# A change to a kernel

A Trainium2 kernel in raw Bass. Each change is traced through the code before it is run; then its result is given, and at the end why.

## The inputs

From the reference program:

~~~python
kernel_name = 'mk_gnn_resnorm_d1_gnn_r32_ce6c53'
~~~

The reference program's inputs, by name, type and shape:

~~~text
x: float32 [3125, 128]
src: int32 [53125]
dst: int32 [53125]
edge_attr_64: float32 [53125, 64]
L0_gnn_u: float32 [1, 4]
L0_gnn_W1: float32 [192, 128]
L0_gnn_b1: float32 [128]
L0_gnn_g1: float32 [128]
L0_gnn_be1: float32 [128]
L0_gnn_W2: float32 [256, 256]
L0_gnn_b2: float32 [256]
L0_gnn_g2: float32 [256]
L0_gnn_be2: float32 [256]
L0_gnn_Wl: float32 [256, 128]
L0_gnn_bl: float32 [128]
~~~

## The kernel

This version passes the check below. Parts that the changes do not touch are left out, as marked.

~~~python
from contextlib import ExitStack
import concourse.bass as bass
from concourse import mybir
F32 = mybir.dt.float32
BF16 = mybir.dt.bfloat16
I32 = mybir.dt.int32
ALU = mybir.AluOpType
ACT = mybir.ActivationFunctionType
AX_X = mybir.AxisListType.X
P = 128
EPS = 1e-5
TINY = 1e-20
TILES = 4
GROUP = TILES * P
U = 4
KEEP = 3
WIN = 64
BEYOND = 64
WIDE = 256
EARLY = 3
QUAD = 32
def gnn_kernel(nc, E, x, xt, src, dst, dst_rows, ea, W1, b1, g1, be1, W2, b2, g2, be2, Wl, bl, out):
    N, F = x.shape
    NI, FE = ea.shape[0], ea.shape[1] // 2
    H2 = W2.shape[1] // P
    NT = 25
    PN = N // NT
    NG = NI * U
    assert F == P and FE * 2 == P and NT * PN == N and H2 == 2
    assert (NG - 1) * GROUP < E <= NG * GROUP
    YROWS = 25 * P
    NB = (N + WIDE) // WIDE
    NAGG = NB * WIDE
    assert NAGG >= N + WIN and NI % 2 == 0
    CH = 4 * PN
    CHUNKS = [(c, min(CH, N - c)) for c in range(0, N, CH)]
    NC = len(CHUNKS)
    DVE_MEAN = 2
    DVE_RELU = 4
    DVE_NORM = [0, 0, 0, 0, 2, 2, 1]
    BATCH = [(t, min(4, NT - t)) for t in range(0, NT, 4)]
    XLOADS = [BATCH[0:1], BATCH[1:2], BATCH[2:4], BATCH[4:]]
    YSAVES = [BATCH[0:2], BATCH[2:4], BATCH[4:6], BATCH[6:]]
    ytab = nc.dram_tensor("ytab", (YROWS, F), F32, kind="Internal").ap()
    h2x_dram = nc.dram_tensor("h2x_dram", (P, H2, N), F32, kind="Internal").ap()
    spill = nc.dram_tensor("spill", (NI, P, TILES * F), F32, kind="Internal").ap()
    rc_dram = nc.dram_tensor("rc_dram", (N,), F32, kind="Internal").ap()
    hot_dram = nc.dram_tensor("hot_dram", (NI, P, U * TILES * WIN), BF16, kind="Internal").ap()
    ctx = ExitStack()
    with ctx:
        def sb(name, shape, dt=F32):
            return ctx.enter_context(nc.sbuf_tensor(name, shape, dt))
        def pb(name, shape):
            return ctx.enter_context(nc.psum_tensor(name, shape, F32))
        def sem(name):
            return ctx.enter_context(nc.semaphore(name))
        GF = TILES * F
# ... lines 58 to 71 left out
        agg = sb("agg", [P, NAGG])
# ... lines 73 to 78 left out
        w1e = sb("w1e", [P, 2, F])
        iota = sb("iota", [P, WIN])
# ... lines 81 to 87 left out
        RCN = NI // 2 - 5
        XTP = NT // RCN
        RCP = 5
        RCW = N // RCP
        CUTS = [(0, PN // 16 * 16), (PN // 16 * 16, PN)]
        NODEIN = 16 * ((H2 + len(CUTS)) * (RCN + 1) + 3 + 3 * H2)
        TAB = 16 * (len(CUTS) * len(YSAVES) + 1)
# ... lines 95 to 97 left out
        giota = hotb[:, :, :].rearrange("p q w -> p (q w)").bitcast(F32)
        at = NI * KEEP * GF
        def tail(n):
            nonlocal at
            at -= n
            return res[:, at:at + n]
        xt0 = tail(N)
        ysb = tail(NT * F)
        dsti = tail(TILES * NG)
        drow = tail(GROUP)
        drowb = tail(P)
        drowf = tail(GROUP)
        rowst = tail(4)
        lows = tail(NG)[0:1, :]
# ... lines 112 to 116 left out
        def head(n):
            nonlocal near
            near += n
            return res[:, near - n:near]
# ... lines 121 to 138 left out
        XP = 10
        XW = XP * NT
        XN = PN // XP
        XLAST = (PN - XN * XP) * NT
        w2x = agg[:, 0:H2 * P]
        h2x = agg[:, 3 * GF:3 * GF + H2 * XW]
        xgt = [agg[:, (1 + k) * GF:(2 + k) * GF] for k in range(2)]
        assert H2 * XW <= 512 and XLAST and XN % 2 == 0 and XN + 1 <= (NI * KEEP * GF - N) // (KEEP * GF) - 1
        psT = [pb(f"psT{i}", [P, 512]) for i in range(2)]
        psH = [pb(f"psH{i}", [P, GF]) for i in range(2)]
        psC = [pb(f"psC{i}", [P, GF]) for i in range(2)]
        psS = pb("psS", [P, 512])
        psX = pb("psX", [P, 512])
        psA = [psH[0], psH[1], psC[0], psC[1]]
        psP = [psH[0], psH[1], psT[0], psC[1]]
        gram = psT[0][:, F:2 * F]
        negu = psX[:, 0:F].unsqueeze(1).broadcast_to([P, TILES, F])
        COLS = [(k, min(512, NAGG - k)) for k in range(0, NAGG, 512)]
        psK = [psT[1], psC[0], psH[0]]
        assert NG <= P and WIN * U <= 512
        BANK = [psT[0], psT[1], psS] + psA
        s_x = [sem(f"x_loaded{k}") for k in range(len(XLOADS))]
        s_w1x = sem("w1x_loaded")
        s_w = sem("w_loaded")
        s_rows = sem("dst_loaded")
        s_src = sem("src_loaded")
        s_cols = sem("cols_loaded")
        s_ident = sem("ident_ready")
        s_pool = sem("pool_chain")
        s_wsgn = sem("w1_signed")
        s_dv = sem("dve_chain")
        s_rowf = sem("rows_as_float")
        s_rowt = sem("rows_turned")
# ... lines 172 to 182 left out
        gathered = [[sem(f"gathered{p}_{i}") for i in range(U)] for p in range(2)]
# ... lines 184 to 186 left out
        h_ready = sem("h_ready")
# ... lines 188 to 253 left out
        def c(i, n=1):
            return col[:, i:i + n]
        def resg(i, q):
            return res[:, bass.ds((i * KEEP + q) * GF, GF)]
        def slot(i, par, q):
            return resg(i, q) if q < KEEP else away[par]
        def tiles(g):
            return g.rearrange("p (j f) -> p j f", j=TILES)
        def first(i, q, back_by):
            return isinstance(i, int) and U * i + q < back_by
        def normalise(act, b, zv, zov):
            t0, n = BATCH[b]
            act.wait_ge(s_ln, b + 1)
            for t in range(t0, t0 + n - DVE_NORM[b]):
                act.activation(zov[:, t, :], zv[:, t, :], ACT.Identity, bias=nm3[0:PN, t:t + 1],
                               scale=rs3[0:PN, t:t + 1]).then_inc(s_zo, 1)
        def counts_out(q):
            q.dma_start(cntc[0:PN, :], cnt[0:1, 0:N]).then_inc(s_cc, 16)
        def counts_to_dram(q):
            q.wait_ge(s_rc, 2)
            q.dma_start(rc_dram.rearrange("(p t) -> p t", t=NT), cntc[0:PN, :]).then_inc(s_rcd, 16)
        def counts_back(q, k):
            if k == 0:
                q.wait_ge(s_rcd, 16)
                q.wait_ge(agg_set, 2)
            cut = slice(k * RCW, (k + 1) * RCW)
            q.dma_start(cnt[:, cut], rc_dram[cut].partition_broadcast(P)).then_inc(s_rcb, 16)
        def invert_counts(dve):
            dve.wait_ge(s_cc, 16)
            dve.tensor_scalar(cntc[0:PN, :], cntc[0:PN, :], 1.0, None, ALU.max).then_inc(s_rc, 1)
            dve.wait_ge(s_rc, 1)
            dve.reciprocal(cntc[0:PN, :], cntc[0:PN, :]).then_inc(s_rc, 1)
        def general(dve, resg):
# ... lines 287 to 295 left out
            dve.tensor_tensor(loc[:, :, :], loc[:, :, :],
                              psT[0][:, 0:NG].unsqueeze(1).broadcast_to([P, TILES, NG]), ALU.add).then_inc(g_iota, 1)
            with dve.Fori(0, NI) as i:
                for q in range(U):
# ... lines 300 to 306 left out
                    with dve.Fori(0, NB) as b:
# ... lines 308 to 312 left out
                        dve.wait_ge(g_hot, NB * g + b + 1)
                        dve.tensor_scalar(now, now, float(WIDE), None, ALU.add).then_inc(g_iota, 1)
                        dve.wait_ge(g_summed, NB * g + b + 1)
                        a = agg[:, bass.ds(b * WIDE, WIDE)]
                        n = cnt[:, bass.ds(b * WIDE, WIDE)]
                        dve.tensor_tensor(a, a, psH[0][:, 0:WIDE], ALU.add)
                        dve.tensor_tensor(n, n, psH[1][:, 0:WIDE], ALU.add).then_inc(g_added, 1)
                        dve.wait_ge(g_added, NB * g + b + 1)
            none = res[:, NI * KEEP * GF - NAGG:NI * KEEP * GF]
            dve.tensor_scalar(none, cnt[:, :], 0.0, None, ALU.is_equal).then_inc(g_added, 1)
            dve.wait_ge(g_added, NB * NG + 1)
            dve.sem_inc(s_masked, 1)
# ... lines 325 to 331 left out
        def _(sp):
# ... lines 333 to 338 left out
            sp.wait_ge(s_w, 1)
            sp.dma_start(w1e[0:FE, 0, :], W1[F:F + FE, :]).then_inc(s_cols, 16)
            sp.dma_start(w1e[FE:P, 1, :], W1[F:F + FE, :]).then_inc(s_cols, 16)
            sp.dma_start(w2x, W2[0:F, :]).then_inc(s_cols, 16)
            for k, v in ((C_G, g1), (C_BE, be1), (C_B1, b1)):
                sp.dma_start(c(k), v.rearrange("(p a) -> p a", a=1)).then_inc(s_cols, 16)
            sp.wait_ge(s_zr, 1)
            sp.dma_start(ytab[N:YROWS, :], zeros[0:YROWS - N, :]).then_inc(s_tab, 16)
            def load_ea(i, half):
                if not first(i, 0, U):
                    sp.wait_ge(prod_ready, U * (i - 1) + 2 * half + 2)
                at = slice(half * 4 * P, (half + 1) * 4 * P)
                sp.dma_start(eat[:, at], ea[bass.ds(i, 1), :, at].rearrange("i p e -> (i p) e")
                             ).then_inc(ea_loaded[half], 16)
            def spill_out(i, par):
                sp.wait_ge(h_ready, U * i + U)
                sp.dma_start(spill[bass.ds(i, 1), :, :].rearrange("a p f -> (a p) f"), away[par]).then_inc(spilled[par], 16)
            for half in range(2):
                load_ea(0, half)
# ... lines 358 to 366 left out
            for k, v in enumerate((g2, be2, b2)):
                for h in range(H2):
                    sp.dma_start(k2[:, 2 * k + h:2 * k + h + 1],
                                 v[h * P:(h + 1) * P].rearrange("(p a) -> p a", a=1)).then_inc(s_nodein, 16)
            for half in range(2):
                load_ea(1, half)
            with sp.Fori(0, NI // 2 - 1) as k:
                for par in range(2):
                    i = 2 * k + par
                    load_ea(i + 2, 0)
                    spill_out(i, par)
                    load_ea(i + 2, 1)
            spill_out(NI - 2, 0)
            sp.wait_ge(s_wide, 1)
            wide = sp.value_load(rowi[0:1, 0:1], min_val=0, max_val=N)
            def load_hot(i, par):
                sp.dma_start((hotb, hotb2)[par][:, :, :].rearrange("p q w -> p (q w)"),
                             hot_dram[bass.ds(i, 1), :, :].rearrange("a p w -> (a p) w")
                             ).then_inc(hot_back[par], 16)
            def load_back(i):
                sp.wait_ge(m_ready, U * i + 1)
                sp.sem_inc(slot_passed, 1)
                sp.wait_ge(reload, 16 * (i + 1))
                sp.sem_inc(slot_passed, 1)
                sp.dma_start(resg(i, 0), spill[bass.ds(i + 1, 1), :, :].rearrange("a p f -> (a p) f")
                             ).then_inc(reload, 16)
            h2v = h2.rearrange("p (h t c) -> p h t c", h=H2, t=NT)
            xnv2 = xn[0:PN, :].rearrange("p (t f) -> p t f", t=NT)
            def load_nodes(k, half):
                for h in range(H2 if half == 0 else 0):
                    sp.dma_start(h2v[:, h, bass.ds(k * XTP, XTP), :],
                                 h2x_dram[:, h, bass.ds(k * XTP * PN, XTP * PN)].rearrange("p (t c) -> p t c", c=PN)
                                 ).then_inc(s_nodein, 16)
                if half == 1:
                    for a, b in CUTS:
                        sp.dma_start(xnv2[a:b, bass.ds(k * XTP, XTP), :],
                                     x[bass.ds(k * XTP * PN, XTP * PN), :].rearrange("(t p) f -> p t f", p=PN)[a:b]
                                     ).then_inc(s_nodein, 16)
            def load_rest():
                for h in range(H2):
                    sp.dma_start(h2v[:, h, RCN * XTP:NT, :],
                                 h2x_dram[:, h, RCN * XTP * PN:N].rearrange("p (t c) -> p t c", c=PN)
                                 ).then_inc(s_nodein, 16)
                for a, b in CUTS:
                    sp.dma_start(xnv2[a:b, RCN * XTP:NT, :],
                                 x[RCN * XTP * PN:N, :].rearrange("(t p) f -> p t f", p=PN)[a:b]).then_inc(s_nodein, 16)
            def load_weights():
                sp.dma_start(w2, W2[F:2 * F, :]).then_inc(s_nodein, 16)
                sp.dma_start(wl.rearrange("p (k c) -> p k c", k=H2), Wl.rearrange("(k p) c -> p k c", k=H2)
                             ).then_inc(s_nodein, 16)
                sp.dma_start(blr[0:PN, :], bl.partition_broadcast(PN)).then_inc(s_nodein, 16)
            sp.wait_ge(spilled[0], 8 * NI)
            sp.wait_ge(hot_saved, 16 * NI)
# ... lines 420 to 425 left out
            with sp.If(wide < WIN):
                load_back(0)
                sp.wait_ge(cnt_whole, len(COLS))
                counts_out(sp)
                def load_step(i, par):
                    sp.wait_ge(hotf_ready, U * (i - 1))
                    sp.sem_inc(slot_passed, 1)
                    load_hot(i, par)
                    load_back(i - 1)
# ... lines 435 to 468 left out
            for b, (t, n) in enumerate(BATCH):
# ... lines 470 to 473 left out
                for c0, c1 in CUTS:
                    sp.dma_start(ov[c0:c1, t:t + n, :], zov[c0:c1, t:t + n, :]).then_inc(s_out, 16)
            sp.wait_ge(s_out, 16 * len(CUTS) * len(BATCH))
        @block.gpsimd
        def _(pool):
            pool.memset(ident[:, :], 0.0).then_inc(s_pool, 1)
            pool.wait_ge(s_pool, 1)
            pool.affine_select(out=ident[:, :], in_=ident[:, :], compare_op=ALU.not_equal, fill=1.0, base=0,
                               pattern=[[-1, P]], channel_multiplier=1).then_inc(s_ident, 1)
            pool.memset(zeros, 0.0).then_inc(s_zr, 1)
            pool.iota(iota[:, :], [[1, WIN]], base=0, channel_multiplier=0,
                      allow_small_or_imprecise_dtypes=True)
            pool.memset(onesb[:, :], 1.0)
            pool.memset(onesf, 1.0).then_inc(s_onesf, 1)
            pool.memset(ones[:, :], 1.0)
            pool.memset(epsc[:, :], EPS)
            pool.drain().then_inc(s_set, 1)
            def gather_x(q):
                rows = slot(0, 0, q)
                for j in range(TILES):
                    pool.indirect_dma_start(
                        rows[:, j * F:(j + 1) * F], None, x,
                        bass.IndirectOffsetOnAxis(ap=srci[:, j, q:q + 1], axis=0)
                    ).then_inc(x_gathered[q], 16)
            def gather(i, q):
                g = U * i + q
                if i >= 2:
                    pool.wait_ge(h_ready, g - 2 * U + 1)
                if q == KEEP and i >= 2:
                    pool.wait_ge(spilled[i % 2], 16 * (i // 2))
                    pool.wait_ge(sq_summed, g - 2 * U + 1)
                if (i + 1) * KEEP * GF > NI * KEEP * GF - N and q == 0:
                    pool.wait_ge(x_ps, XN + 1)
                rows = res[:, (i * KEEP + q) * GF:(i * KEEP + q + 1) * GF] if q < KEEP else away[i % 2]
                for j in range(TILES):
                    pool.indirect_dma_start(
                        rows[:, j * F:(j + 1) * F], None, ytab,
                        bass.IndirectOffsetOnAxis(ap=srci[:, j, g:g + 1], axis=0)
                    ).then_inc(gathered[i % 2][q], 16)
            pool.wait_ge(s_src, 16)
            for q in range(EARLY):
                if q == EARLY - 1:
                    pool.wait_ge(s_yps, len(BATCH))
                gather_x(q)
            pool.wait_ge(s_tab, TAB)
# ... lines 519 to 522 left out
            def add_window(i, q):
                g = U * i + q
                base = nc.values_load(basei[0:1, bass.ds(g, 1)], engines=(mybir.EngineType.Pool,), min_val=0,
                                      max_val=N, skip_runtime_bounds_check_because="dst holds node numbers")
                pool.wait_ge(wsum_ready, g + 1)
                if not first(i, q, 1):
                    pool.wait_ge(agg_added, g)
                w = agg[:, bass.ds(base, WIN)]
                pool.tensor_tensor(w, w, wsum[:, q, :], ALU.add).then_inc(agg_added, 1)
            pool.wait_ge(s_wide, 1)
            wide = pool.value_load(rowi[0:1, 0:1], min_val=0, max_val=N)
# ... lines 534 to 550 left out
        def _(pe):
            pe.wait_ge(s_ident, 1)
            def spread_bases():
                pe.wait_ge(s_rowf, 2)
                pe.matmul(psT[0][:, 0:NG], drowb[0:NG, :], ident[0:NG, 0:NG], start=True, stop=True)
                pe.transpose(psT[1][0:1, 0:NG], rowst[0:NG, 2:3], ident[0:NG, 0:NG]).then_inc(s_rowt, 1)
            xtv = xt0.rearrange("f (t p) -> f t p", t=NT)
            LISTS = len(BATCH) - 1
# ... lines 559 to 567 left out
                    last = pe.matmul(psH[b % 2][0:PN, t * F:(t + 1) * F], xtv[:, t0 + t, :], w1x[:, :],
                                     start=True, stop=True)
                last.then_inc(s_yps, 1)
            pe.wait_ge(s_idx, 1)
            pe.wait_ge(s_set, 1)
            pe.wait_ge(s_wsgn, 2)
            def product(i, q):
                g = U * i + q
                if q % 2 == 0:
                    pe.wait_ge(ea_loaded[q // 2], 16 * (i + 1))
                pe.wait_ge(h_ready, g - U + 1)
                for b in range(2):
                    last = pe.matmul(psP[q][:, b * 2 * F:(b + 1) * 2 * F], ea_cols(q, b),
                                     w1e[:, :, :].rearrange("p a f -> p (a f)"), start=True, stop=True)
                last.then_inc(prod_ready, 1)
            def ea_cols(q, b):
                at = (q * 2 + b) * P
                return eat[:, at:at + P]
            def turn_first(q):
                if q < EARLY:
                    pe.wait_ge(x_gathered[q], 64)
                    if q >= 2:
                        pe.wait_ge(xg_copied, q - 1)
                    for j in range(TILES):
                        last = pe.transpose(psC[q % 2][:, j * P:(j + 1) * P], slot(0, 0, q)[:, j * F:(j + 1) * F],
                                            ident[:, :])
                    last.then_inc(xg_turned, 1)
            def product_first(q):
                if q % 2 == 0:
                    pe.wait_ge(ea_loaded[q // 2], 16)
                if q == 0:
                    pe.wait_ge(s_ysb, len(BATCH))
                if q == 2:
                    pe.wait_ge(s_idx, 1)
                for b in range(2):
                    last = pe.matmul(psP[q][:, b * 2 * F:(b + 1) * 2 * F], ea_cols(q, b),
                                     w1e[:, :, :].rearrange("p a f -> p (a f)"), start=(b == 0), stop=(q >= EARLY and b == 1))
                if q < EARLY:
                    pe.wait_ge(xg_copied, q + 1)
                    for j in range(TILES):
                        last = pe.matmul(psP[q][:, j * F:(j + 1) * F], xgt[q % 2][:, j * P:(j + 1) * P], w1x[:, :],
                                         start=False, stop=(j == TILES - 1))
                last.then_inc(prod_ready, 1)
            def counts(i):
                pe.wait_ge(hotb_ready, U * (i + 1))
                if not (isinstance(i, int) and i == 0):
                    pe.wait_ge(cnt_placed, i)
                for j in range(TILES):
                    last = pe.matmul(psC[0][:, 0:U * WIN].rearrange("p (q w) -> p q w", q=U), onesb[:, :],
                                     hotb[:, :, j * WIN:(j + 1) * WIN], start=(j == 0), stop=(j == TILES - 1))
                last.then_inc(cnt_ps, 1)
            def x_product(k, n):
                if not (isinstance(k, int) and k == 0):
                    pe.wait_ge(x_out, H2 * k)
                for h in range(H2):
                    last = pe.matmul(psT[1][:, h * XW:h * XW + n * NT].rearrange("o (p t) -> o p t", t=NT), w2x[:, h * P:(h + 1) * P],
                                     xtv[:, :, bass.ds(k * XP, n)].rearrange("f t p -> f p t"), start=True, stop=True)
                last.then_inc(x_ps, 1)
            def edge_step(i):
                for q in range(U):
                    product(i, q)
                counts(i)
            turn_first(0)
            for q in range(U):
                if q < U - 1:
                    turn_first(q + 1)
                product_first(q)
            counts(0)
            x_product(0, XP)
            edge_step(1)
            with pe.Fori(2, XN + 1) as i:
                x_product(i - 1, XP)
                edge_step(i)
            x_product(XN, PN - XN * XP)
            with pe.Fori(XN + 1, NI) as i:
                edge_step(i)
            pe.wait_ge(cnt_placed, NI)
            pe.wait_ge(s_onesf, 1)
            pe.wait_ge(x_out, H2 * (XN + 1))
            pe.wait_ge(h_ready, NG - U + 1)
            for n, (c0, cw) in enumerate(COLS):
                if n >= len(psK):
                    pe.wait_ge(cnt_whole, n - len(psK) + 1)
                pe.matmul(psK[n % len(psK)][:, 0:cw], onesf, cnt[:, c0:c0 + cw], start=True, stop=True
                          ).then_inc(cnt_summed, 1)
            for k in range(2):
                pe.wait_ge(s_folded, k + 1)
                pe.matmul(psT[0][:, k:k + 1], folded[k], ones[:, :], start=(k == 0), stop=False)
            pe.wait_ge(h_ready, NG)
            for j in range(TILES):
                h = away[1][:, j * F:(j + 1) * F]
# ... lines 659 to 661 left out
            pe.wait_ge(s_uin, 1)
            pe.matmul(psX[:, 0:F], onesf, work[:, 3, 0:F], start=True, stop=True).then_inc(s_ups, 1)
            pe.wait_ge(s_wide, 1)
            wide = pe.value_load(rowi[0:1, 0:1], min_val=0, max_val=N)
            def window_sum(i, q):
                g = U * i + q
                pe.wait_ge(m_ready, g + 1)
                pe.wait_ge(hotf_ready, g + 1)
                if not first(i, q, 4):
                    pe.wait_ge(wsum_ready, g - 3)
                for j in range(TILES):
                    n = min(WIN + BEYOND, (TILES - j) * WIN)
                    last = pe.matmul(psA[q][:, 0:n], mx[:, q, j * F:(j + 1) * F], hotf[:, q, j * WIN:j * WIN + n],
                                     start=(j == 0), stop=(j == TILES - 1))
                last.then_inc(summed, 1)
            pe.wait_ge(cnt_whole, len(COLS))
            with pe.If(wide < WIN):
                for q in range(U):
# ... lines 680 to 683 left out
            with pe.Else():
                pe.wait_ge(g_base, 1)
                pe.matmul(psT[0][:, 0:NG], work[0:1, 3, F:2 * F], work[0:1, 2, 0:NG], start=True,
                          stop=True).then_inc(g_base, 1)
                with pe.Fori(0, NG) as g:
                    with pe.Fori(0, NB) as b:
# ... lines 690 to 704 left out
            for k, (n, h) in enumerate(prods):
# ... lines 706 to 710 left out
                if k >= len(BANK):
                    pe.wait_ge(s_h2, k - len(BANK) + 1)
                pe.matmul(BANK[k % len(BANK)][:, 0:cw], w2[:, h * P:(h + 1) * P], agg[:, c0:c0 + cw], start=True,
                          stop=True).then_inc(s_h2ps, 1)
            def bias(b):
                for t in range(BATCH[b][1]):
                    pe.matmul(BANK[b][0:PN, t * F:(t + 1) * F], ident[0:PN, 0:PN], blr[0:PN, :], start=(t == 0),
                              stop=False)
            pe.wait_ge(s_h2, len(prods))
            pe.wait_ge(s_nodein, NODEIN)
            for b in range(4):
                bias(b)
            assert len(BATCH) <= len(BANK)
            for b, (t0, n) in enumerate(BATCH):
                pe.wait_ge(s_h2r, b + 1 if b < DVE_RELU else H2 * (b + 1) - DVE_RELU)
                pe.wait_ge(s_h2rd, min(b + 1, DVE_RELU))
                for t in range(n):
# ... lines 728 to 736 left out
        def _(act):
            act.dma_start(gbc, g1.partition_broadcast(P)).then_inc(s_w1x, 16)
            act.dma_start(srci[:, :, :], src).then_inc(s_src, 16)
            act.dma_start(w1x[:, :], W1[0:F, :]).then_inc(s_w1x, 16)
            act.dma_start(drow[0:NG, :].bitcast(I32), dst_rows).then_inc(s_rows, 16)
            act.dma_start(dsti.bitcast(I32).rearrange("p (j g) -> p j g", j=TILES), dst).then_inc(s_rows, 16)
            for b, (t, n) in enumerate(BATCH):
                act.wait_ge(s_yps, b + 1)
                act.activation(ysb[0:PN, t * F:(t + n) * F], psH[b % 2][0:PN, 0:n * F], ACT.Copy).then_inc(s_ysb, 1)
            def x_rows_out(q):
                act.wait_ge(xg_turned, q + 1)
                if q >= 2:
                    act.wait_ge(prod_ready, q - 1)
                act.activation(xgt[q % 2], psC[q % 2][:, :], ACT.Copy).then_inc(xg_copied, 1)
            def squares(i, q):
                g = U * i + q
                act.wait_ge(h_ready, g + 1)
                if not first(i, q, U):
                    act.wait_ge(sq_summed, g if q == 0 else g - U + 1)
                act.activation(sq[q], resg(i, q), ACT.Square).then_inc(sq_ready, 1)
            def hot_out(i):
                act.wait_ge(hotb_ready, U * i + U)
                act.dma_start(hot_dram[bass.ds(i, 1), :, :].rearrange("a p w -> (a p) w"),
                              hotb[:, :, :].rearrange("p q w -> p (q w)")).then_inc(hot_saved, 16)
            def x_product_out(k, n):
                act.wait_ge(x_ps, k + 1)
                if not (isinstance(k, int) and k == 0):
                    act.wait_ge(x_saved, 16 * k)
                for h in range(H2):
                    act.activation(h2x[:, h * XW:h * XW + n * NT], psT[1][:, h * XW:h * XW + n * NT], ACT.Copy).then_inc(x_out, 1)
                act.wait_ge(x_out, H2 * (k + 1))
                act.dma_start(h2x_dram[:, :, bass.ds(k * XW, n * NT)],
                              h2x.rearrange("p (h c) -> p h c", h=H2)[:, :, 0:n * NT]).then_inc(x_saved, 16)
            def whole_counts(n):
                c0, cw = COLS[n]
                act.wait_ge(cnt_summed, n + 1)
                act.activation(cnt[:, c0:c0 + cw], psK[n % len(psK)][:, 0:cw], ACT.Copy).then_inc(cnt_whole, 1)
            def edge_step(i, k=None, n=XP):
                for q in range(KEEP):
                    if isinstance(i, int) and i == 0 and q + 1 < EARLY:
                        x_rows_out(q + 1)
                    squares(i, q)
                    if q == 0 and k is not None:
                        x_product_out(k, n)
                hot_out(i)
# ... lines 782 to 800 left out
            def mark_edgeless(half):
                if half == 0:
                    act.wait_ge(cnt_whole, len(COLS))
                    act.wait_ge(x_saved, 16 * (XN + 1))
                cut = slice(half * NAGG // 2, (half + 1) * NAGG // 2)
                act.activation(agg[:, cut], cnt[:, cut], ACT.Relu, bias=ones[:, :], scale=-1.0).then_inc(agg_set, 1)
# ... lines 807 to 813 left out
            def hot_rows(i, q, par, uses):
                g = U * i + q
                if q == 0:
                    act.wait_ge(hot_back[par], 16 * uses)
                if not first(i, q, 4):
                    act.wait_ge(summed, g - 3)
                act.activation(hotf[:, q, :], (hotb, hotb2)[par][:, q, :], ACT.Copy).then_inc(hotf_ready, 1)
            def window_out(i, q):
                g = U * i + q
                act.wait_ge(summed, g + 1)
                if not first(i, q, 4):
                    act.wait_ge(agg_added, g - 3)
                act.activation(wsum[:, q, :], psA[q][:, 0:WIN], ACT.Copy).then_inc(wsum_ready, 1)
            def spread_step(i, par, uses):
                for q in range(U):
                    hot_rows(i, q, par, uses)
                    if q >= 2:
                        window_out(i, q - 2)
                    elif not (isinstance(i, int) and i == 0):
                        window_out(i - 1, q + 2)
# ... lines 834 to 857 left out
            def relu(n):
                c0, cw = CHUNKS[n]
                for h in range(H2 if n >= DVE_RELU else 1):
                    act.activation(h2r[:, h * N + c0:h * N + c0 + cw], h2[:, h * N + c0:h * N + c0 + cw], ACT.Relu,
                                   bias=colh[:, 12 + h:13 + h], scale=colh[:, 10 + h:11 + h]).then_inc(s_h2r, 1)
# ... lines 863 to 872 left out
        def _(dve):
            chain = [0]
            def link(ins):
                chain[0] += 1
                ins.then_inc(s_dv, 1)
                dve.wait_ge(s_dv, chain[0])
            dve.memset(w1e[:, :, :], 0.0).then_inc(s_w, 1)
            dve.memset(cnt[:, :], 0.0)
            dve.wait_ge(s_w1x, 32)
# ... lines 882 to 888 left out
            link(dve.tensor_reduce(rowst[0:NG, 1:2], drowf[0:NG, :], AX_X, ALU.max))
            dve.tensor_copy(drowb[0:NG, :], rowst[0:NG, 0:1].broadcast_to([NG, P])).then_inc(s_rowf, 1)
            dve.tensor_tensor(rowst[0:NG, 2:3], rowst[0:NG, 1:2], rowst[0:NG, 0:1], ALU.subtract).then_inc(s_rowf, 1)
            dve.wait_ge(s_cols, 16 * 6)
# ... lines 893 to 916 left out
            def onehot_b(i, q):
                g = U * i + q
                if q == 0 and not first(i, 0, U):
                    dve.wait_ge(cnt_ps, i)
                    dve.wait_ge(hot_saved, 16 * i)
                dve.tensor_tensor(hotb[:, q, :].rearrange("p (j w) -> p j w", j=TILES),
                                  iota[:, :].unsqueeze(1).broadcast_to([P, TILES, WIN]),
                                  loc[:, :, bass.ds(g, 1)].broadcast_to([P, TILES, WIN]), ALU.is_equal).then_inc(hotb_ready, 1)
            def make_h(i, par, nth, q):
                g = U * i + q
                dve.wait_ge(prod_ready, g + 1)
                if isinstance(i, int) and i == 0 and q < EARLY:
                    dve.tensor_copy(slot(i, par, q), psP[q][:, :]).then_inc(h_ready, 1)
                    return
                dve.wait_ge(gathered[par][q], 64 * (nth - 1) if par == 0 and q < EARLY else 64 * nth)
                dve.tensor_tensor(slot(i, par, q), psP[q][:, :], slot(i, par, q), ALU.add).then_inc(h_ready, 1)
            def sum_h(i, par, q):
                g = U * i + q
                dve.wait_ge(h_ready, g + 1)
                if not first(i, q, 1):
                    dve.wait_ge(h_summed, g)
                dve.tensor_tensor(psS[:, :], slot(i, par, q), psS[:, :], ALU.add).then_inc(h_summed, 1)
            def sum_sq(i, par, q):
                g = U * i + q
                if q < KEEP:
                    dve.wait_ge(sq_ready, KEEP * i + q + 1)
                    s = sq[q]
                else:
                    s = sq[0]
                    dve.wait_ge(sq_summed, g)
                    dve.tensor_tensor(s, slot(i, par, q), slot(i, par, q), ALU.mult).then_inc(sq_own, 1)
                    dve.wait_ge(sq_own, i + 1)
                if q < KEEP and not first(i, q, 1):
                    dve.wait_ge(sq_summed, g)
                dve.tensor_tensor(psX[:, :], s, psX[:, :], ALU.add).then_inc(sq_summed, 1)
            def fold(k, ps):
                dve.tensor_reduce(folded[k], ps[:, :].rearrange("p (j f) -> p f j", j=TILES), AX_X, ALU.add
                                  ).then_inc(s_folded, 1)
            def place_counts(i):
                bases = [nc.values_load(basei[0:1, bass.ds(U * i + q, 1)], engines=(mybir.EngineType.DVE,),
                                        min_val=0, max_val=N,
                                        skip_runtime_bounds_check_because="dst holds node numbers") for q in range(U)]
                dve.wait_ge(cnt_ps, i + 1)
                if not (isinstance(i, int) and i == 0):
                    dve.wait_ge(cnt_placed, i)
                for q in range(U):
                    r = QUAD * q
                    last = dve.tensor_copy(cnt[r:r + 1, bass.ds(bases[q], WIN)],
                                           psC[0][r:r + 1, q * WIN:(q + 1) * WIN])
                last.then_inc(cnt_placed, 1)
            def edge_step(i, par, nth):
                for q in range(U):
                    make_h(i, par, nth, q)
                    if q < U - 1:
                        onehot_b(i, q + 1)
                    else:
                        onehot_b(i + 1, 0)
                    sum_h(i, par, q)
                    if q == U - 1:
                        place_counts(i)
                    sum_sq(i, par, q)
            def last_step(i, par, nth):
                for q in range(U):
                    make_h(i, par, nth, q)
                    if q == U - 1:
                        break
                    for k in range(1, U if q == 0 else 0):
                        onehot_b(i, k)
                    sum_h(i, par, q)
                    if q == 0:
                        place_counts(i)
                    if q == U - 2:
                        dve.wait_ge(h_summed, NG - 1)
                        fold(0, psS)
                    sum_sq(i, par, q)
                    if q == U - 2:
                        dve.wait_ge(sq_summed, NG - 1)
                        fold(1, psX)
            dve.wait_ge(s_set, 1)
            dve.wait_ge(s_idx, 1)
            onehot_b(0, 0)
            edge_step(0, 0, 1)
            edge_step(1, 1, 1)
            with dve.Fori(1, NI // 2 - 1) as k:
                for par in range(2):
                    edge_step(2 * k + par, par, k + 1)
            edge_step(NI - 2, 0, NI // 2)
            last_step(NI - 1, 1, NI // 2)
            def bn(ins):
                bnc[0] += 1
                ins.then_inc(s_bn1, 1)
                dve.wait_ge(s_bn1, bnc[0])
            bnc = [0]
# ... lines 1010 to 1028 left out
            def maxes(i, q):
                g = U * i + q
                if not first(i, q, 4):
                    dve.wait_ge(summed, g - 3)
                if q < KEEP:
                    hin = resg(i, q)
                else:
                    dve.wait_ge(reload, 16 * (i + 1))
                    hin = back if isinstance(i, int) and i == 0 else resg(i - 1, 0)
                dve.tensor_tensor(tiles(mx[:, q, :]), tiles(hin), negu, ALU.max).then_inc(m_ready, 1)
            def sum_step(i):
                for q in range(U):
                    maxes(i, q)
# ... lines 1042 to 1046 left out
            with dve.If(wide < WIN):
                sum_step(0)
                dve.wait_ge(agg_set, 2)
                dve.tensor_scalar(agg[:, :], agg[:, :], c(C_U), -1.0, ALU.mult, ALU.mult).then_inc(agg_set, 1)
                sum_step(1)
                invert_counts(dve)
# ... lines 1053 to 1064 left out
            for n, (c0, cw) in enumerate(CHUNKS):
                for h in range(H2):
                    k = H2 * n + h
                    dve.wait_ge(s_h2ps, k + 1)
                    hc = h2[:, h * N + c0:h * N + c0 + cw]
                    dve.tensor_tensor(hc, BANK[k % len(BANK)][:, 0:cw], hc, ALU.add).then_inc(s_h2, 1)
                dve.wait_ge(s_h2, H2 * n + 1)
                dve.bn_stats(bsv[:, n, :], h2[:, c0:c0 + cw]).then_inc(s_h2st, 1)
# ... lines 1073 to 1081 left out
            def b2n(ins):
                bn2[0] += 1
                ins.then_inc(s_bn2, 1)
                dve.wait_ge(s_bn2, bn2[0])
# ... lines 1086 to 1114 left out
            def out_relu(b):
                t0, n = BATCH[b]
                dve.wait_ge(s_ops, b + 1)
                dve.scalar_tensor_tensor(out=z[0:PN, t0 * F:(t0 + n) * F], in0=BANK[b][0:PN, 0:n * F], scalar=0.0,
                                         in1=xn[0:PN, t0 * F:(t0 + n) * F], op0=ALU.max, op1=ALU.add).then_inc(s_z, 1)
            def row_stats(b):
                t0, n = BATCH[b]
                dve.wait_ge(s_z, b + 1)
                for t in range(t0, t0 + n):
                    ins = dve.bn_stats(b3[:, t, :], zv[:, t, :])
                ins.then_inc(s_rst, 1)
            def join_stats(b):
                t0, n = BATCH[b]
                dve.wait_ge(s_rst, b + 1)
                for t in range(t0, t0 + n):
                    ins = dve.bn_aggr(m3[:, t, :], b3[:, t, :])
                ins.then_inc(s_rag, 1)
            def rstd(b):
                t0, n = BATCH[b]
                dve.wait_ge(s_sqrt3, b + 1)
                dve.reciprocal(rs3[0:PN, t0:t0 + n], rs3[0:PN, t0:t0 + n]).then_inc(s_rs, 1)
            def shift(b):
                t0, n = BATCH[b]
                dve.wait_ge(s_rs, b + 1)
                dve.scalar_tensor_tensor(out=nm3[0:PN, t0:t0 + n], in0=m3[:, t0:t0 + n, 0], scalar=-1.0,
                                         in1=rs3[0:PN, t0:t0 + n], op0=ALU.mult, op1=ALU.mult).then_inc(s_ln, 1)
            zov = zo[0:PN, :].rearrange("p (t f) -> p t f", t=NT)
            def normalise_last(b):
                t0, n = BATCH[b]
                dve.wait_ge(s_ln, b + 1)
                for t in range(t0 + n - DVE_NORM[b], t0 + n):
                    dve.tensor_scalar(zov[:, t, :], zv[:, t, :], rs3[0:PN, t:t + 1], nm3[0:PN, t:t + 1], ALU.mult,
                                      ALU.add).then_inc(s_zod, 1)
            NBT = len(BATCH)
            for b in range(NBT + 2):
# ... lines 1150 to 1157 left out
_INS = ['x', 'src', 'dst', 'edge_attr_64', 'L0_gnn_W1', 'L0_gnn_b1', 'L0_gnn_g1', 'L0_gnn_be1', 'L0_gnn_W2',
        'L0_gnn_b2', 'L0_gnn_g2', 'L0_gnn_be2', 'L0_gnn_Wl', 'L0_gnn_bl']
def kernel(**inputs):
# ... lines 1161 to 1166 left out
    x, src, dst, ea = (given[name] for name in _INS[:4])
    N, F = x.shape
    E, FE = ea.shape
    NT = 25
    NG = -(-E // GROUP)
    def whole_groups(a, fill):
        return np.concatenate([a, np.full((NG * GROUP - E,) + a.shape[1:], fill, a.dtype)])
    src, dst, ea = whole_groups(src, N), whole_groups(dst, N), whole_groups(ea, 0)
    laid = {
        'x': x,
        'x_turned': x.reshape(N // NT, NT, F).transpose(2, 1, 0),
        'src': src.reshape(NG, P, TILES).transpose(1, 2, 0),
        'dst': dst.reshape(NG, P, TILES).transpose(1, 2, 0),
        'dst_rows': dst.reshape(NG, GROUP),
        'edge_attr': ea.reshape(NG // U, U, P, 2, 2, FE).transpose(0, 4, 5, 1, 3, 2).reshape(NG // U, 2 * FE, U * 2 * P),
    }
    laid.update((name, given[name]) for name in _INS[4:])
    for name, a in laid.items():
        a = np.ascontiguousarray(a)
        arrays[f"in_{name}"] = a
        args.append(nc.dram_tensor(f"in_{name}", a.shape, mybir.dt.from_np(a.dtype), kind="ExternalInput").ap())
    shape = inputs['x'].shape
    args.append(nc.dram_tensor("out_dram", shape, F32, kind="ExternalOutput").ap())
# ... lines 1190 to 1193 left out
~~~

## The check

Each version is built for the chip and then run in the instruction-level simulator with its race detector on. The run must end, and the outputs must be finite and agree with the reference within bounds. A version can fail by a data race, a semaphore race, a deadlock, NaN or inf, wrong values, a read of memory that it has not written, or a refusal by the build. The simulator fills memory that was never written with NaN and refuses most reads of bytes that still belong to an earlier tile.

## Change 1, to the kernel above

~~~diff
--- before.py
+++ after.py
@@ -19,7 +19,9 @@
 WIDE = 256
 EARLY = 3
 QUAD = 32
-def gnn_kernel(nc, E, x, xt, src, dst, dst_rows, ea, W1, b1, g1, be1, W2, b2, g2, be2, Wl, bl, out):
+ROWS0 = 2
+ROWS1 = 22
+def gnn_kernel(nc, E, x, xt, src, src_rows, dst, dst_rows, ea, W1, b1, g1, be1, W2, b2, g2, be2, Wl, bl, out):
     N, F = x.shape
     NI, FE = ea.shape[0], ea.shape[1] // 2
     H2 = W2.shape[1] // P
@@ -101,8 +103,13 @@
             nonlocal at
             at -= n
             return res[:, at:at + n]
+        ysb = tail(NT * F)
+        NR = ROWS1 - ROWS0
+        srcb = tail(NR * P)
+        nodeid = tail(NT)
+        TAB0 = at
         xt0 = tail(N)
-        ysb = tail(NT * F)
+        XT0 = at
         dsti = tail(TILES * NG)
         drow = tail(GROUP)
         drowb = tail(P)
@@ -143,7 +150,12 @@
         w2x = agg[:, 0:H2 * P]
         h2x = agg[:, 3 * GF:3 * GF + H2 * XW]
         xgt = [agg[:, (1 + k) * GF:(2 + k) * GF] for k in range(2)]
-        assert H2 * XW <= 512 and XLAST and XN % 2 == 0 and XN + 1 <= (NI * KEEP * GF - N) // (KEEP * GF) - 1
+        assert H2 * XW <= 512 and XLAST and XN % 2 == 0 and XN + 1 <= XT0 // (KEEP * GF) - 1
+        NODECUT = [(0, 7), (7, 13), (13, 19), (19, NT)]
+        nhot = [agg[:, H2 * P:H2 * P + 7 * P], agg[:, 3 * GF + H2 * XW:3 * GF + H2 * XW + 7 * P]]
+        assert ROWS0 % 2 == 0 and ROWS1 * KEEP * GF <= TAB0 and H2 * P + 7 * P <= 3 * GF and ROWS0 < XN < ROWS1
+        def noded(i):
+            return ROWS0 <= i < ROWS1
         psT = [pb(f"psT{i}", [P, 512]) for i in range(2)]
         psH = [pb(f"psH{i}", [P, GF]) for i in range(2)]
         psC = [pb(f"psC{i}", [P, GF]) for i in range(2)]
@@ -162,6 +174,11 @@
         s_w = sem("w_loaded")
         s_rows = sem("dst_loaded")
         s_src = sem("src_loaded")
+        s_node = sem("node_numbers_ready")
+        s_srcb = sem("src_rows_spread")
+        s_srcf = sem("src_rows_as_float")
+        nhot_ready = sem("node_onehots_ready")
+        nhot_used = sem("node_onehots_used")
         s_cols = sem("cols_loaded")
         s_ident = sem("ident_ready")
         s_pool = sem("pool_chain")
@@ -370,6 +387,8 @@
                                  v[h * P:(h + 1) * P].rearrange("(p a) -> p a", a=1)).then_inc(s_nodein, 16)
             for half in range(2):
                 load_ea(1, half)
+            sp.dma_start(srcb.bitcast(I32), src_rows.rearrange("k p -> (k p)").partition_broadcast(P)
+                         ).then_inc(s_srcb, 16)
             with sp.Fori(0, NI // 2 - 1) as k:
                 for par in range(2):
                     i = 2 * k + par
@@ -483,6 +502,8 @@
             pool.memset(zeros, 0.0).then_inc(s_zr, 1)
             pool.iota(iota[:, :], [[1, WIN]], base=0, channel_multiplier=0,
                       allow_small_or_imprecise_dtypes=True)
+            pool.iota(nodeid, [[1, NT]], base=0, channel_multiplier=NT,
+                      allow_small_or_imprecise_dtypes=True).then_inc(s_node, 1)
             pool.memset(onesb[:, :], 1.0)
             pool.memset(onesf, 1.0).then_inc(s_onesf, 1)
             pool.memset(ones[:, :], 1.0)
@@ -502,10 +523,12 @@
                 if q == KEEP and i >= 2:
                     pool.wait_ge(spilled[i % 2], 16 * (i // 2))
                     pool.wait_ge(sq_summed, g - 2 * U + 1)
-                if (i + 1) * KEEP * GF > NI * KEEP * GF - N and q == 0:
+                if (i + 1) * KEEP * GF > XT0 and q == 0:
                     pool.wait_ge(x_ps, XN + 1)
+                if (i + 1) * KEEP * GF > TAB0 and q == 0:
+                    pool.wait_ge(nhot_used, len(NODECUT) * NR)
                 rows = res[:, (i * KEEP + q) * GF:(i * KEEP + q + 1) * GF] if q < KEEP else away[i % 2]
-                for j in range(TILES):
+                for j in range(1 if noded(i) and q == KEEP else 0, TILES):
                     pool.indirect_dma_start(
                         rows[:, j * F:(j + 1) * F], None, ytab,
                         bass.IndirectOffsetOnAxis(ap=srci[:, j, g:g + 1], axis=0)
@@ -571,15 +594,23 @@
             pe.wait_ge(s_idx, 1)
             pe.wait_ge(s_set, 1)
             pe.wait_ge(s_wsgn, 2)
-            def product(i, q):
+            def product(i, q, more=False):
                 g = U * i + q
                 if q % 2 == 0:
                     pe.wait_ge(ea_loaded[q // 2], 16 * (i + 1))
                 pe.wait_ge(h_ready, g - U + 1)
                 for b in range(2):
                     last = pe.matmul(psP[q][:, b * 2 * F:(b + 1) * 2 * F], ea_cols(q, b),
-                                     w1e[:, :, :].rearrange("p a f -> p (a f)"), start=True, stop=True)
+                                     w1e[:, :, :].rearrange("p a f -> p (a f)"), start=(b == 0 or not more),
+                                     stop=not more)
                 last.then_inc(prod_ready, 1)
+            def node_rows(i, b):
+                t0, t1 = NODECUT[b]
+                pe.wait_ge(nhot_ready, len(NODECUT) * (i - ROWS0) + b + 1)
+                for t in range(t0, t1):
+                    last = pe.matmul(psP[KEEP][:, 0:F], nhot[b % 2][0:PN, (t - t0) * P:(t - t0 + 1) * P],
+                                     ysb[0:PN, t * F:(t + 1) * F], start=False, stop=(t == NT - 1))
+                last.then_inc(nhot_used, 1)
             def ea_cols(q, b):
                 at = (q * 2 + b) * P
                 return eat[:, at:at + P]
@@ -623,24 +654,34 @@
                     last = pe.matmul(psT[1][:, h * XW:h * XW + n * NT].rearrange("o (p t) -> o p t", t=NT), w2x[:, h * P:(h + 1) * P],
                                      xtv[:, :, bass.ds(k * XP, n)].rearrange("f t p -> f p t"), start=True, stop=True)
                 last.then_inc(x_ps, 1)
-            def edge_step(i):
+            def edge_step(i, this_noded, last_noded):
                 for q in range(U):
-                    product(i, q)
-                counts(i)
+                    product(i, q, this_noded and q == KEEP)
+                    if last_noded and q < 2:
+                        for b in (2 * q, 2 * q + 1):
+                            node_rows(i - 1, b)
+                    if q == 2:
+                        counts(i - 1)
             turn_first(0)
             for q in range(U):
                 if q < U - 1:
                     turn_first(q + 1)
                 product_first(q)
-            counts(0)
             x_product(0, XP)
-            edge_step(1)
-            with pe.Fori(2, XN + 1) as i:
-                x_product(i - 1, XP)
-                edge_step(i)
+            for i in range(1, ROWS0 + 1):
+                edge_step(i, noded(i), noded(i - 1))
+                x_product(i, XP)
+            with pe.Fori(ROWS0 + 1, XN) as i:
+                edge_step(i, True, True)
+                x_product(i, XP)
+            edge_step(XN, True, True)
             x_product(XN, PN - XN * XP)
-            with pe.Fori(XN + 1, NI) as i:
-                edge_step(i)
+            with pe.Fori(XN + 1, ROWS1) as i:
+                edge_step(i, True, True)
+            edge_step(ROWS1, False, True)
+            with pe.Fori(ROWS1 + 1, NI) as i:
+                edge_step(i, False, False)
+            counts(NI - 1)
             pe.wait_ge(cnt_placed, NI)
             pe.wait_ge(s_onesf, 1)
             pe.wait_ge(x_out, H2 * (XN + 1))
@@ -922,14 +963,34 @@
                 dve.tensor_tensor(hotb[:, q, :].rearrange("p (j w) -> p j w", j=TILES),
                                   iota[:, :].unsqueeze(1).broadcast_to([P, TILES, WIN]),
                                   loc[:, :, bass.ds(g, 1)].broadcast_to([P, TILES, WIN]), ALU.is_equal).then_inc(hotb_ready, 1)
-            def make_h(i, par, nth, q):
+            def make_h(i, par, nth, q, node=False):
                 g = U * i + q
                 dve.wait_ge(prod_ready, g + 1)
                 if isinstance(i, int) and i == 0 and q < EARLY:
                     dve.tensor_copy(slot(i, par, q), psP[q][:, :]).then_inc(h_ready, 1)
                     return
-                dve.wait_ge(gathered[par][q], 64 * (nth - 1) if par == 0 and q < EARLY else 64 * nth)
+                if q < KEEP:
+                    dve.wait_ge(gathered[par][q], 64 * (nth - 1) if par == 0 and q < EARLY else 64 * nth)
+                elif node:
+                    dve.wait_ge(gathered[par][q], 64 + 48 * (nth - 1))
+                else:
+                    dve.wait_ge(gathered[par][q], sum(48 if noded(m) else 64 for m in range(par, i + 1, 2)))
+                if node and q == KEEP:
+                    h = slot(i, par, q)
+                    dve.wait_ge(nhot_used, len(NODECUT) * (i - ROWS0 + 1))
+                    dve.tensor_tensor(h[:, F:GF], psP[q][:, F:GF], h[:, F:GF], ALU.add)
+                    dve.tensor_copy(h[:, 0:F], psP[q][:, 0:F]).then_inc(h_ready, 1)
+                    return
                 dve.tensor_tensor(slot(i, par, q), psP[q][:, :], slot(i, par, q), ALU.add).then_inc(h_ready, 1)
+            def node_onehots(i, b):
+                n = len(NODECUT) * (i - ROWS0) + b
+                t0, t1 = NODECUT[b]
+                if not (isinstance(i, int) and n < 2):
+                    dve.wait_ge(nhot_used, n - 1)
+                dve.tensor_tensor(nhot[b % 2][0:PN, 0:(t1 - t0) * P].rearrange("p (t e) -> p t e", t=t1 - t0),
+                                  srcb[0:PN, bass.ds((i - ROWS0) * P, P)].unsqueeze(1).broadcast_to([PN, t1 - t0, P]),
+                                  nodeid[0:PN, t0:t1].unsqueeze(2).broadcast_to([PN, t1 - t0, P]), ALU.is_equal
+                                  ).then_inc(nhot_ready, 1)
             def sum_h(i, par, q):
                 g = U * i + q
                 dve.wait_ge(h_ready, g + 1)
@@ -964,9 +1025,12 @@
                     last = dve.tensor_copy(cnt[r:r + 1, bass.ds(bases[q], WIN)],
                                            psC[0][r:r + 1, q * WIN:(q + 1) * WIN])
                 last.then_inc(cnt_placed, 1)
-            def edge_step(i, par, nth):
+            def edge_step(i, par, nth, node):
                 for q in range(U):
-                    make_h(i, par, nth, q)
+                    make_h(i, par, nth, q, node)
+                    if node and q < 2:
+                        for b in (2 * q, 2 * q + 1):
+                            node_onehots(i, b)
                     if q < U - 1:
                         onehot_b(i, q + 1)
                     else:
@@ -995,12 +1059,19 @@
             dve.wait_ge(s_set, 1)
             dve.wait_ge(s_idx, 1)
             onehot_b(0, 0)
-            edge_step(0, 0, 1)
-            edge_step(1, 1, 1)
-            with dve.Fori(1, NI // 2 - 1) as k:
+            edge_step(0, 0, 1, False)
+            dve.wait_ge(s_srcb, 16)
+            dve.wait_ge(s_node, 1)
+            dve.tensor_copy(srcb[0:PN, :], srcb[0:PN, :].bitcast(I32)).then_inc(s_srcf, 1)
+            dve.wait_ge(s_srcf, 1)
+            edge_step(1, 1, 1, False)
+            edge_step(2, 0, 2, True)
+            edge_step(3, 1, 2, True)
+            with dve.Fori(ROWS0 // 2 + 1, ROWS1 // 2) as k:
                 for par in range(2):
-                    edge_step(2 * k + par, par, k + 1)
-            edge_step(NI - 2, 0, NI // 2)
+                    edge_step(2 * k + par, par, k + 1, True)
+            for i in range(ROWS1, NI - 1):
+                edge_step(i, i % 2, i // 2 + 1, False)
             last_step(NI - 1, 1, NI // 2)
             def bn(ins):
                 bnc[0] += 1
@@ -1176,6 +1247,7 @@
         'x': x,
         'x_turned': x.reshape(N // NT, NT, F).transpose(2, 1, 0),
         'src': src.reshape(NG, P, TILES).transpose(1, 2, 0),
+        'src_rows': src.reshape(NG // U, U, P, TILES)[ROWS0:ROWS1, KEEP, :, 0],
         'dst': dst.reshape(NG, P, TILES).transpose(1, 2, 0),
         'dst_rows': dst.reshape(NG, GROUP),
         'edge_attr': ea.reshape(NG // U, U, P, 2, 2, FE).transpose(0, 4, 5, 1, 3, 2).reshape(NG // U, 2 * FE, U * 2 * P),
~~~

### Trace

1. The diff in order:
- `ROWS0 = 2`, `ROWS1 = 22`, and a new argument `src_rows`.
- `ysb` moves to the top of `res`; `srcb` (20*128) and `nodeid` (25) are new; `TAB0` and `XT0` mark starts; `dsti` and later tails shift down.
- `nhot` is two slices of `agg`, with `NODECUT` and `noded`. Five semaphores are added.
- SP loads `srcb`; Pool writes `nodeid`; `gather` gets moved guards and skips j=0 at q=3 of noded rows.
- PE: `product(more)`, `node_rows` into `psP[3]` = `psC[1]`, `counts` one step later, loops split.
- DVE: new `make_h` waits and a split add, `node_onehots`, int-to-float copy, loops split.
- Host: `src_rows`.

2. Layout. `res` holds NI*1536 floats. YROWS - N rows come from `zeros`; N = 3125 (PN = 125, XN = 12, XLAST = 125) satisfies the printed asserts and serves as the example, with NI = 32. `ysb` takes 3200, `srcb` 2560, `nodeid` 25: TAB0 = 49152 - 5785 = 43367. XT0 = 40242. ROWS1*1536 = 33792 <= TAB0, and 13 <= 40242//1536 - 1 = 25. No new SBUF or PSUM allocation appears.

3. Can a gather overwrite a live table? `if (i + 1) * KEEP * GF > XT0` first holds at i = 26 and waits `x_ps` 13, covering `xt0`. `> TAB0` first holds at i = 28 and waits `nhot_used` 80, which is 4*20 uses; each use follows `nhot_ready`, so both the DVE reads of `srcb`/`nodeid` and the PE reads of `ysb` are finished. The save of `ysb` is covered by `pool.wait_ge(s_tab, TAB)`. Row 28 lies after row 21, so the wait cannot block its own supply. Tails below XT0 are row-number preparation; the tails of the omitted lines are not guessed at.

4. `agg` overlays: `w2x` 0..255, `nhot[0]` 256..1151, `xgt` 512..1535, `h2x` 1536..2035, `nhot[1]` 2036..2931, inside NAGG = 3328. Does `nhot[0]` clobber `xgt`? `xgt` is last read by `product_first(2)`. The first one-hot is issued after `make_h(2, ..., 0)` waits `prod_ready` 9, so those reads are complete. `mark_edgeless` writes `agg` only after `cnt_whole`, behind PE's final matmuls. Cuts of 7, 6, 6, 6 tiles fit.

5. Data for the one-hots. `src_rows` is `[ROWS0:ROWS1, KEEP, :, 0]`, shape (20, 128), element p of tile j=0, like `srci[:, 0, g]`. SP broadcasts it; DVE waits `s_srcb` 16, converts in place at equal width, and waits `s_srcf`. `nodeid` is p*25 + t, awaited by `s_node`. `x_turned` gives node p*25 + t at (t, p), so `ysb[p, t]` is that node. A filler src of N matches none and yields zero, like the zero row of `ytab`. `laid` order matches the new signature.

6. Accumulation. With `more`, b=0 has start=True and b=1 start=False. By the Trainium skill's PSUM page, first_mm clears the whole bank's bits: b=1 overwrites columns 256..511, and `node_rows` with start=False adds onto columns 0..127, whose bits b=0 set. Does anything start in that bank between? `product(i+1, 0)` and `(i+1, 1)` go to psH, `counts` to `psC[0]`, `x_product` to `psT[1]`; none touches `psC[1]`. The next `product(i+1, 3)` waits `h_ready` 4i+4.

7. Semaphore counts on `gathered[par][3]`. i=2: nth=2, wait 64+48 = 112; i=20: nth=11, 64+480 = 544, equal to one full row and ten of 48. i=22: the sum is 64 + 10*48 + 64 = 608. These sums use Python ints, since rows from `ROWS1` are unrolled. The next same-parity gather waits for `h_ready`, so no increments mix.

8. `make_h` for noded rows: the first add carries no increment, and the following copy carries `h_ready`. The skill makes the Vector queue strict FIFO; the readers are ordered behind the later instruction, and the two write disjoint columns. Column block 0 is not gathered; is the old content still being spilled? Gather of j=1..3 waits `spilled`, and `make_h` waits those gathers, so the chain reaches the copy.

9. Deadlock, trip i=2. DVE: `make_h(2,0)`, one-hots 0 and 1, later `make_h(2,1)`, then one-hot 2 waits `nhot_used` 1. PE: `product(3,0)` needs `h_ready` 9, already met, and `ea_loaded[0]` 64, whose load waits `prod_ready` 10, already met. `node_rows(2,0)` and `(2,1)` run. `product(3,1)` needs `h_ready` 10, met by `make_h(2,1)`. Then `node_rows(2,2)` and `(2,3)` bring `nhot_used` to 4, the value `make_h(2,3)` awaits. No step needs h(2,3). `x_product(2)` in between waits `x_out` 4; the ACT step calls are left out, but the order x0, e1, x1, e2, ..., e12, x12 is unchanged, and ACT needs nothing later than h(2,0) for it on a k = i-1 or k = i mapping.

10. A middle trip i=10: one-hot n=32 waits 31, the use of n=30 in the same buffer. Last noded trip 21: uses 77..80 run inside `edge_step(ROWS1, False, True)`. The buffer rule `n - 1` is exact.

11. Does moving `counts` block? DVE at step i, q=3 waits `cnt_ps` i+1 in `onehot_b(i+1, 0)`. PE runs `counts(i)` after `product(i+1, 2)`, needing `h_ready` 4i+3 and `ea_loaded[1]`, whose load waits `prod_ready` 4i+4 and sits behind `spill_out(i-1)`; all hold before h(i,3). `hotb_ready` 4(i+1) is reached at q=2. At the end, `counts(NI-1)` follows `product(NI-1, 3)`, as before; `last_step` needs it at q=0, after h(NI-2,3). For i=0, `counts(0)` follows `product(1,2)`, needing `h_ready` 3.

12. Does removing the early `counts(0)` wait expose `x_product(0)` to an unloaded `w2x`? `pe.wait_ge(s_wsgn, 2)` stands ahead; the signing of `w1e` needs `s_cols`, whose printed DVE wait is all six loads. Part of that code is omitted.

13. Operand legality. The matmul has 125 partitions on both sides, 128 output columns, fp32, one bank. The one-hot has both SBUF inputs starting at partition 0, so the skill's cross-quadrant hazard does not arise. Added unrolling makes `place_counts` call `values_load` about 64 times in DVE code against 24; register handling there is not shown.

14. Forecast. No printed line gives a fault. The riskiest access is the `psC[1]` read in `make_h` during an open accumulation; `dve.wait_ge(nhot_used, len(NODECUT) * (i - ROWS0 + 1))` closes it. The remaining doubts are the omitted tails and register use. A pass is expected.

Verdict before the run: it passes the check (chance of passing: 77 in 100).

### Result

The version passed the check. It also gave the right result on a Trainium2 chip.

## Why change 1 passed

A near version deadlocked:

~~~text
DeadlockException: Deadlock detected!
simulate(): machine quiescent with 8 timeline(s) still parked — deadlock:
  Core 0: PE waits for DVE, DVE waits for PE.
  The program has branches, so an instruction said to be still to come may never run.
  Core 0: PE is stuck at I-2236 (EventSemaphore, just before kernel.py:647): hotb_ready (Sem153) is 10 and must be >= 12. DVE I-3551 (TensorTensor, kernel.py:962) would add 1, but comes 2 instructions after I-3548, where DVE is stuck; 29 more instructions would add to it.
[cut]
~~~

From that version to this one:

~~~diff
--- before.py
+++ after.py
@@ -661,5 +661,6 @@
                         for b in (2 * q, 2 * q + 1):
                             node_rows(i - 1, b)
-                counts(i)
+                    if q == 2:
+                        counts(i - 1)
             turn_first(0)
             for q in range(U):
@@ -667,5 +668,4 @@
                     turn_first(q + 1)
                 product_first(q)
-            counts(0)
             x_product(0, XP)
             for i in range(1, ROWS0 + 1):
@@ -682,4 +682,5 @@
             with pe.Fori(ROWS1 + 1, NI) as i:
                 edge_step(i, False, False)
+            counts(NI - 1)
             pe.wait_ge(cnt_placed, NI)
             pe.wait_ge(s_onesf, 1)
~~~

The easiest place to break is the PE/DVE handshake around `counts`. In a noded step, DVE's third `node_onehots` of row i waits for `nhot_used` before it refills a buffer. Only `node_rows(i, 0)`, issued by PE in step i+1, can raise that count.

The near version ran `counts(i)` at the end of `edge_step(i)`. For i=2 it waits `hotb_ready` 12, and the message shows 10. DVE had written 9 by the end of step 1 and one more after its first two node one-hots of row 2. After `sum_h` and `sum_sq` come `make_h(2, ..., 1)` and then `node_onehots(2, 2)` with n=2, which waits `nhot_used` 1. The printed part of the message does not name the semaphore of I-3548, but it says that DVE waits for PE. The only other PE counts awaited between `onehot_b(2, 1)` and `onehot_b(2, 2)` are `prod_ready` 10, which PE raised before it reached `counts(2)`, and `nhot_used` 2, which `node_onehots(2, 3)` awaits behind `nhot_used` 1, so DVE is stuck on `nhot_used` 1. PE could raise it only after passing `counts(2)`, so the two wait on each other.

Here `if q == 2:` / `counts(i - 1)` puts `counts(2)` after `node_rows(2, 0..3)`. DVE then reaches `onehot_b(2, 3)`, which brings `hotb_ready` to 12 before anything needs `cnt_ps` 3. Its next uses, in `onehot_b(3, 0)` and `place_counts(2)`, come later. The rule comes from the code: an in-order PE wait must not precede the work that frees the producer it waits for. The message confirms the cycle.

The trace in hindsight. The forecast was right. Steps 9 and 11 decided it together: step 9 followed `nhot_used` through row 2, and step 11 checked that `counts(i)` can run after `product(i+1, 2)`, with `hotb_ready` 4(i+1) reached at q=2. Step 14 named the `psC[1]` read as the riskiest access, while the near run shows the placement of `counts` was the narrower spot. Steps 2 and 3 used N = 3125 and NI = 32 as an example, and the 64 calls of step 13 also rest on NI = 32. The message's 29 further instructions that add to `hotb_ready` fit NI = 26 when counted in the printed DVE code; then TAB0 is 34151, the two gather guards first hold at rows 20 and 22, and step 13's count is 40, with the same conclusions. Steps 3, 9, 12 and 13 rested partly on left-out lines: the other tails, the ACT step calls, the signing of `w1e` and register handling. The pass settles those doubts for this input, and the chip run gave the right result too.

To carry over. When a change makes one engine refill a buffer only after a later step of another engine, check that no wait of that other engine, placed before the freeing work, needs something the first engine issues behind its refill. Here that meant moving `counts` behind `node_rows`.
